# A change to a kernel

A Trainium2 kernel in raw Bass. Each change is traced through the code before it is run; then its result is given, and at the end why.

## The inputs

From the reference program:

~~~python
kernel_name = 'mk_adj_preln_d2_adj_r2_7c07cb'
~~~

The reference program's inputs, by name, type and shape:

~~~text
x: float32 [128, 128, 256]
adj: int32 [128, 128, 128]
L0_gnn_attn_w: float32 [3, 512]
L0_gnn_attn_b: float32 [3]
L0_gnn_W1: float32 [3, 256, 1024]
L0_gnn_b1: float32 [3, 1024]
L0_gnn_W2: float32 [3, 1024, 256]
L0_gnn_b2: float32 [3, 256]
L0_gnn_g1: float32 [3, 256]
L0_gnn_beta1: float32 [3, 256]
L0_gnn_g2: float32 [3, 256]
L0_gnn_beta2: float32 [3, 256]
L1_gnn_W: float32 [256, 256]
L1_gnn_a1: float32 [256, 1]
L1_gnn_a2: float32 [256, 1]
~~~

## The kernel

This version passes the check below. Parts that the changes do not touch are left out, as marked.

~~~python
from contextlib import ExitStack
import concourse.bass as bass
from concourse import mybir
ALU = mybir.AluOpType
ACT = mybir.ActivationFunctionType
AX_X = mybir.AxisListType.X
F32 = mybir.dt.float32
F16 = mybir.dt.float16
BF16 = mybir.dt.bfloat16
I32 = mybir.dt.int32
P = 128
EPS = 1e-5
SLOPE = 0.2
BIG = float(2.0 ** 100)
WSCALE = 64.0
LEAST = -3.0e38
GB = 4
SLOTS = 4
FIRST = -3
def graph_networks_kernel(nc, x, adj, attn_w, attn_b, W1, b1, W2, b2, g1, beta1, g2, beta2,
                          L1_W, L1_a1, L1_a2, out):
    B, NODES, D = x.shape
    L = attn_w.shape[0]
    F = W1.shape[2]
    assert NODES == P and D == 2 * P and F % P == 0 and B % (GB * SLOTS) == 0
    KD = D // P
    MF = F // P
    T = GB * P
    PER = L * SLOTS
    ITERS = B // (GB * SLOTS)
    STAGES = ITERS * PER
# ... lines 32 to 38 stand in the diff
        return it * (SLOTS * per) + (s * per + upto)
    def has(it, k):
        return not isinstance(it, int) or 0 <= it * PER + k < STAGES
    def has_group(it, s):
        return not isinstance(it, int) or 0 <= it * SLOTS + s < GROUPS
    def layer(k):
        return (k % PER) // SLOTS
    def l1_of(k):
        return (k - LAG1) // 3, (k - LAG1) % 3
    def apart(eng):
        eng.sem_inc(carrier, 1)
# ... lines 50 to 57 left out
    with ExitStack() as ctx:
        def sb(name, shape, dt=F32):
            return ctx.enter_context(nc.sbuf_tensor(name, [P] + shape, dt))
        def bank(name):
            return ctx.enter_context(nc.psum_tensor(name, [P, T], F32))
        def sem(name):
            return ctx.enter_context(nc.semaphore(name))
        psH = [bank(f"psH{i}") for i in range(2)]
        psY = [bank(f"psY{i}") for i in range(2)]
        psG = [bank(f"psG{i}") for i in range(2)]
        psT0 = bank("psT0")
# ... lines 69 to 73 left out
        b1col = sb("b1col", [L, MF])
        b1raw = sb("b1raw", [L, MF])
# ... lines 76 to 78 left out
        rows = sb("rows", [L, 6, D])
        abias = sb("abias", [L, 1])
        l1w = sb("l1w", [KD, D])
# ... lines 82 to 88 stand in the diff
        adjt = sb("adjt", [GB, P])
        xs = [sb(f"xs{i}", [GB, D]) for i in range(SLOTS)]
        x1 = [sb(f"x1_{i}", [GB, D]) for i in range(SLOTS)]
        mask0 = [sb(f"mask0_{i}", [GB, P], BF16) for i in range(SLOTS)]
        scol = [sb(f"scol{i}", [2 * GB]) for i in range(SLOTS)]
        junk = sb("junk", [2 * GB, D], BF16)
        vv = sb("vv", [GB, P])
        e1 = sb("e1", [GB, P])
# ... lines 97 to 102 stand in the diff
        mv1 = sb("mv1", [GB, 2])
        ln1 = sb("ln1", [4, GB])
        rb = [sb(f"rb{i}", [GB, D]) for i in range(2)]
# ... lines 106 to 108 left out
        ghi = sb("ghi", [MF, T], F16)
        glo = sb("glo", [MF, T], F16)
        rr = sb("rr", [GB, D])
        st2 = sb("st2", [GB, 6])
        mv2 = sb("mv2", [GB, 2])
        ln2 = sb("ln2", [4, GB])
        st0 = sb("st0", [GB, 6])
        mv0 = sb("mv0", [GB, 2])
        ln0 = sb("ln0", [4, GB])
        adj1 = sb("adj1", [GB, P], I32)
        mask1 = sb("mask1", [GB, P], BF16)
        st3 = sb("st3", [GB, 6])
        mv3 = sb("mv3", [GB, 2])
        ln3 = sb("ln3", [4, GB])
        hl = sb("hl", [GB, D])
        lscol = sb("lscol", [2 * GB])
        lv = sb("lv", [GB, P])
        le1 = sb("le1", [GB, P])
# ... lines 127 to 132 stand in the diff
        b2row = ea[:, 0:L, :]
        ob = [sb(f"ob{i}", [GB, D]) for i in range(2)]
        stage_w = [g[:].rearrange("p a b -> p (a b)").bitcast(F32) for g in (ghi, glo)]
# ... lines 136 to 141 left out
        out_st = [sem(f"out_st{i}") for i in range(2)]
        made = sem("made")
# ... lines 144 to 152 left out
        p_stats = sem("p_stats")
        p_small = sem("p_small")
        relu_ok = sem("relu_ok")
        mask0_ok = sem("mask0_ok")
        score_cols = sem("score_cols")
        sj_ps = sem("sj_ps")
        masked = sem("masked")
        soft_small = sem("soft_small")
        exps = sem("exps")
        probs = sem("probs")
        pt_ps = sem("pt_ps")
        pt_ok = sem("pt_ok")
        agg_ps = sem("agg_ps")
        y_ok = sem("y_ok")
        ln1_small = sem("ln1_small")
        n_ok = sem("n_ok")
        nt_ps = sem("nt_ps")
        h_hi = sem("h_hi")
        h_lo = sem("h_lo")
        rb_ok = sem("rb_ok")
        ffn1_ps = sem("ffn1_ps")
        gelu_ok = sem("gelu_ok")
        g_hi = sem("g_hi")
        g_ok = sem("g_ok")
        ffn2_ps = sem("ffn2_ps")
        r_ok = sem("r_ok")
        ln2_stats = sem("ln2_stats")
        ln2_small = sem("ln2_small")
        n2_ok = sem("n2_ok")
        x_ok = sem("x_ok")
        x1_ok = sem("x1_ok")
        l_stats = sem("l_stats")
        l_small = sem("l_small")
        l_relu = sem("l_relu")
        mask1_ok = sem("mask1_ok")
        l_cols = sem("l_cols")
        l_sj = sem("l_sj")
        l_masked = sem("l_masked")
        l_soft = sem("l_soft")
        l_exps = sem("l_exps")
        l_probs = sem("l_probs")
# ... lines 194 to 199 stand in the diff
        l_out = sem("l_out")
        x_dram = x.rearrange("(g b) n d -> n g b d", b=GB)
        out_dram = out.rearrange("(g b) n d -> n g b d", b=GB)
        adj_dram = adj.rearrange("(g b) i j -> i g b j", b=GB)
        CONSTS = 10 * L + 3
        def grp(dram, it, s):
            return dram[:, bass.ds(it * SLOTS + s, 1), :, :].rearrange("n g b d -> n (g b) d")
        def flat(t):
            return t.rearrange("p b d -> p (b d)")
        block = ctx.enter_context(nc.Block())
        @block.sync
        def _(sp):
# ... lines 212 to 239 left out
            with nc.allow_non_contiguous_dma(reason="a small constant"):
                for i, a in enumerate((L1_a1, L1_a2)):
                    sp.dma_start(l1a[:, :, i:i + 1], a.rearrange("(k p) o -> p k o", p=P)).then_inc(consts_in, 16)
            piece(0)
            piece(1)
            def window(it, k):
                if has(it, k + 4) and layer(k + 4) == 0:
                    load_group(it, (k + 4) // PER * SLOTS + (k + 4) % PER)
                if isinstance(it, int) and it == 0 and FIRST <= k < FIRST + L - 1:
                    piece(2 * (k - FIRST) + 2)
                    piece(2 * (k - FIRST) + 3)
                if has(it, k) and layer(k) == 2:
                    s = k % SLOTS
                    if not isinstance(it, int) or it >= 1:
                        sp.wait_ge(l_out, group(it, s - SLOTS, 2, 2))
# ... lines 255 to 270 stand in the diff
        @block.tensor
        def _(pe):
            def hidden_bias(l):
# ... lines 274 to 284 left out
            def folded_scores():
# ... lines 286 to 290 left out
                last.then_inc(uu_ps, 1)
            def score_rows(cols, done):
                for b in range(GB):
                    last = pe.matmul(psT0[:, b * P:(b + 1) * P], cols[:, b:b + 1].broadcast_to((P, P)),
                                     ident[:], start=True, stop=True)
                last.then_inc(done, 1)
            def turn_probs(src, done):
                for b in range(GB):
                    last = pe.transpose(psT1[:, b * P:(b + 1) * P], src[:, b, :], ident[:])
# ... lines 300 to 308 stand in the diff
                        last.then_inc(done, 1)
            def ffn1(it, k, m):
                l, h = layer(k), k % 2
                if m == 0:
                    pe.wait_ge(h_lo, stage(it, k, 2, 2))
                    if isinstance(it, int) and it == 0 and k % SLOTS == 0:
                        pe.wait_ge(w_ok, 2 * l + 2)
                if m >= 2:
                    pe.wait_ge(gelu_ok, stage(it, k, MF, m - 1))
                n = 0
                for c in range(KD):
                    for w, t in ((w1h, hth), (w1h, htl), (w1l, hth)):
                        last = pe.matmul(psH[m % 2][:], w[:, l, c, m * P:(m + 1) * P], t[h][:, c, :],
# ... lines 322 to 341 stand in the diff
                q, phase = l1_of(k)
# ... lines 343 to 392 stand in the diff
            def scale_piece(n):
                l = n // 2
                act.wait_ge(stage_in[n % 2], 16 * (l + 1))
                if n % 2 == 0:
                    act.wait_ge(b1_ps, l + 1)
                    for c in range(KD):
                        w = stage_w[0][:, c * F:(c + 1) * F]
                        last = act.activation(w, w, ACT.Copy, scale=g1s[:, l, c:c + 1])
                else:
                    last = act.activation(stage_w[1], stage_w[1], ACT.Copy, scale=WSCALE)
                last.then_inc(scaled, 1)
            def norm(dst, src, ln, func):
                for b in range(GB):
                    last = act.activation(dst[:, b, :], src[:, b, :], func,
                                          bias=ln[:, 3, b:b + 1], scale=ln[:, 1, b:b + 1])
                return last
            def two_exps(v, s, ea_, eb_):
                for b in range(GB):
                    act.activation(ea_[:, b, :], v[:, b, :], ACT.Exp, bias=s[:, 4, b:b + 1])
                for b in range(GB):
                    last = act.activation(eb_[:, b, :], v[:, b, :], ACT.Exp, bias=s[:, 6, b:b + 1], scale=SLOPE)
                return last
            def gelu(it, k, m):
                act.wait_ge(ffn1_ps, stage(it, k, MF, m + 1))
                if has(it, k - 1) or m >= 3:
                    act.wait_ge(g_ok, stage(it, k, MF, m - 2))
# ... lines 419 to 425 stand in the diff
            def window(it, k):
                q, phase = l1_of(k)
                l1 = has_group(it, q)
                if isinstance(it, int) and it == 0 and FIRST < k < FIRST + L:
                    scale_piece(2 * (k - FIRST))
# ... lines 431 to 469 stand in the diff
        @block.vector
        def _(dve):
# ... lines 472 to 479 left out
            def hidden_bias(l):
                dve.wait_ge(b1_ps, l + 1)
                dve.tensor_tensor(b1col[:, l, :], psH[0][:, 0:MF], b1raw[:, l, :], ALU.add).then_inc(b1_ok, 1)
            def stats(src, st, lo, hi):
                for b in range(lo, hi):
                    last = dve.bn_stats(st[:, b, :], src[:, b, :])
                return last
            def mean_var(st, mv):
                apart(dve)
                for b in range(GB):
                    last = dve.bn_aggr(mv[:, b, :], st[:, b, :])
                return last
            def dot_scores(src, wj, wi, cols):
                for h, w in enumerate((wj, wi)):
                    for b in range(GB):
                        last = dve.tensor_tensor_reduce(junk[:, h * GB + b, :], src[:, b, :], w, 1.0, 0.0,
                                                        ALU.mult, ALU.add, cols[:, h * GB + b:h * GB + b + 1])
                return last
            def mask_rows(mask, v, s):
                apart(dve)
                for b in range(GB):
                    last = dve.tensor_tensor_reduce(v[:, b, :], psT0[:, b * P:(b + 1) * P], mask[:, b, :], 1.0,
                                                    LEAST, ALU.add, ALU.max, s[:, 0, b:b + 1])
                return last
            def gelu_parts(it, k, m):
                n = (k * MF + m) % 3
                dve.wait_ge(gelu_ok, stage(it, k, MF, m + 1))
# ... lines 507 to 525 stand in the diff
            dve.tensor_copy(uu[:].rearrange("p a d -> p (a d)"), psH[1][:]).then_inc(uu_ok, 1)
            split_piece(0)
            split_piece(1)
            def window(it, k):
                q, phase = l1_of(k)
                l1 = has_group(it, q)
                if isinstance(it, int) and it == 0 and FIRST < k < FIRST + L:
# ... lines 533 to 639 stand in the diff
            pool.memset(ident[:], 0.0).then_inc(zeroed, 1)
# ... lines 641 to 653 stand in the diff
                pool.wait_ge(s, at(1))
                pool.tensor_tensor(ln[:, 1, :], ln[:, 0, :], mhalf[:], ALU.pow).then_inc(s, 1)
                pool.wait_ge(s, at(2))
                pool.tensor_tensor(ln[:, 2, :], mv[:, :, 0], ln[:, 1, :], ALU.mult).then_inc(s, 1)
                pool.wait_ge(s, at(3))
                apart(pool)
                pool.tensor_scalar(ln[:, 3, :], ln[:, 2, :], -1.0, None, ALU.mult).then_inc(s, 1)
            def shifts(t, c, s, at):
                pool.tensor_tensor(t[:, 1, :], t[:, 0, :], c, ALU.add).then_inc(s, 1)
                pool.wait_ge(s, at(1))
                apart(pool)
                pool.tensor_scalar(t[:, 2, :], t[:, 1, :], SLOPE, None, ALU.mult).then_inc(s, 1)
                pool.tensor_scalar(t[:, 1, :], t[:, 1, :], 0.0, 1.0 - SLOPE, ALU.max, ALU.mult).then_inc(s, 1)
                pool.tensor_scalar(t[:, 5, :], c, SLOPE, None, ALU.mult).then_inc(s, 1)
                pool.wait_ge(s, at(4))
                pool.tensor_tensor(t[:, 3, :], t[:, 1, :], t[:, 2, :], ALU.add).then_inc(s, 1)
                pool.wait_ge(s, at(5))
                pool.tensor_tensor(t[:, 4, :], c, t[:, 3, :], ALU.subtract).then_inc(s, 1)
                pool.tensor_tensor(t[:, 6, :], t[:, 5, :], t[:, 3, :], ALU.subtract).then_inc(s, 1)
# ... lines 673 to 687 stand in the diff
                    pool.wait_ge(n2_ok, stage(it, k - 1, 1, 1))
                    pool.tensor_tensor(rr[:], rr[:], rows[:, l, 2:3, :].broadcast_to((P, GB, D)),
                                       ALU.mult).then_inc(x_ok, 1)
                    pool.wait_ge(x_ok, stage(it, k - 1, 2, 1))
                    dst = rr if last_layer else xs[s]
                    pool.tensor_tensor(dst[:], rr[:], rows[:, l, 3:4, :].broadcast_to((P, GB, D)),
                                       ALU.add).then_inc(x_ok, 1)
                    if last_layer:
                        g = (k - 1) // PER * SLOTS + s
# ... lines 697 to 708 stand in the diff
                    apart(pool)
                    pool.tensor_copy(adjt[:], adjin[:]).then_inc(mask0_ok, 1)
                    pool.wait_ge(mask0_ok, group(it, g, 3, 1))
                    pool.tensor_tensor(adjt[:], adjt[:], ident[:].rearrange("p (a j) -> p a j", a=1)
                                       .broadcast_to((P, GB, P)), ALU.add).then_inc(mask0_ok, 1)
                    pool.wait_ge(mask0_ok, group(it, g, 3, 2))
                    apart(pool)
                    pool.tensor_scalar(mask0[g % SLOTS][:], adjt[:], 0.0, -BIG, ALU.is_le, ALU.mult).then_inc(mask0_ok, 1)
                if l1 and phase == 0:
# ... lines 718 to 746 stand in the diff
_OUTS = [((128, 128, 256), 'float32')]
def kernel(**inputs):
# ... lines 749 to 765 left out
~~~

## The check

Each version is built for the chip and then run in the instruction-level simulator with its race detector on. The run must end, and the outputs must be finite and agree with the reference within bounds. A version can fail by a data race, a semaphore race, a deadlock, NaN or inf, wrong values, a read of memory that it has not written, or a refusal by the build. The simulator fills memory that was never written with NaN and refuses most reads of bytes that still belong to an earlier tile. The race detector takes semaphore waits and drains, with what follows from them, as order. Queue order serves between TensorE's matmuls and transposes, except in the row-tile case below; on another engine it does not order a compute instruction's write after an earlier compute instruction's read, whatever the distance. It also counts as data races, when nothing orders them, two engines on one PSUM bank and 32-partition quadrant, reads included; two matmuls from different row tiles of one tiling mode into one bank and quadrant; and two Pool instructions in which different Q7 cores both read or both write the same 16 partitions, the cores being counted from each operand's start partition. A wait on an engine's compute instruction covers its earlier compute instructions. Most reads of SBUF or PSUM bytes last written under another tensor's name are refused, padding included.

## Change 1, to the kernel above

~~~diff
--- before.py
+++ after.py
@@ -32,7 +32,7 @@
     GROUPS = ITERS * SLOTS
     LAG1 = PER - 2
     assert L == 3 and ITERS >= 3
-    LAST = 3 * (GROUPS - 1) + LAG1 + 2
+    LAST = 3 * GROUPS + LAG1
     def stage(it, k, per, upto):
         return it * (PER * per) + (k * per + upto)
     def group(it, s, per, upto):
@@ -82,7 +82,6 @@
         l1a = sb("l1a", [KD, 2])
         uu = sb("uu", [2, D])
         ident = sb("ident", [P])
-        onescol = sb("onescol", [2])
         mhalf = sb("mhalf", [GB])
         xin = sb("xin", [GB, D])
         adjin = sb("adjin", [GB, P], I32)
@@ -97,6 +96,7 @@
         e2 = sb("e2", [GB, P])
         pts = sb("pts", [GB, P])
         sm = sb("sm", [8, GB])
+        rsum = sb("rsum", [GB])
         rinv = sb("rinv", [GB])
         yb = sb("yb", [GB, D])
         st1 = sb("st1", [GB, 6])
@@ -127,6 +127,7 @@
         le2 = sb("le2", [GB, P])
         lpts = sb("lpts", [GB, P])
         lsm = sb("lsm", [8, GB])
+        lrsum = sb("lrsum", [GB])
         lrinv = sb("lrinv", [GB])
         hp = sb("hp", [GB, D])
         ea = sb("ea", [GB, D])
@@ -194,6 +195,7 @@
         l_pt = sem("l_pt")
         l_pt_ok = sem("l_pt_ok")
         l_agg = sem("l_agg")
+        l_recip = sem("l_recip")
         l_hp = sem("l_hp")
         l_min = sem("l_min")
         l_ea = sem("l_ea")
@@ -255,16 +257,16 @@
                     apart(sp)
                     sp.dma_start(x1[s][:], grp(x_dram, it, s)).then_inc(res_in[s], 16)
                 q, phase = l1_of(k)
+                if phase == 0 and has_group(it, q - 1):
+                    sp.wait_ge(l_out, group(it, q - 1, 2, 2))
+                    apart(sp)
+                    sp.dma_start(grp(out_dram, it, q - 1), ob[(q - 1) % 2][:]).then_inc(out_st[(q - 1) % 2], 16)
                 if has_group(it, q):
                     if phase == 0:
                         if not isinstance(it, int) or it * SLOTS + q >= 1:
                             sp.wait_ge(mask1_ok, group(it, q, 1, 0))
                         apart(sp)
                         sp.dma_start(adj1[:], grp(adj_dram, it, q)).then_inc(adj1_in, 16)
-                    if phase == 2:
-                        sp.wait_ge(l_out, group(it, q, 2, 2))
-                        apart(sp)
-                        sp.dma_start(grp(out_dram, it, q), ob[q % 2][:]).then_inc(out_st[q % 2], 16)
             walk(sp, window)
             for o in out_st:
                 sp.wait_ge(o, 16 * (GROUPS // 2))
@@ -300,9 +302,6 @@
                 last.then_inc(done, 1)
             def aggregate(pt, vals, done):
                 for b in range(GB):
-                    last = pe.matmul(psT0[:, b:b + 1], pt[:, b, :], onescol[:, 0:1], start=True, stop=True)
-                last.then_inc(done, 1)
-                for b in range(GB):
                     last = pe.matmul(psG[b // 2][:, b % 2 * D:(b % 2 + 1) * D], pt[:, b, :], vals[:, b, :],
                                      start=True, stop=True)
                     if b % 2:
@@ -322,20 +321,20 @@
                                          start=(n == 0), stop=(n == 3 * KD - 1))
                         n += 1
                 last.then_inc(ffn1_ps, 1)
-            def ffn2(it, k, b):
+            def ffn2(it, k, c):
                 l = layer(k)
-                if b % 2 == 0 and has(it, k - 1):
-                    pe.wait_ge(r_ok, stage(it, k - 1, 2, b // 2 + 1))
-                for c in range(MF):
-                    if b == 0:
-                        pe.wait_ge(g_ok, stage(it, k, MF, c + 1))
+                if c == 0 and has(it, k - 1):
+                    pe.wait_ge(r_ok, stage(it, k - 1, 2, 2))
+                pe.wait_ge(g_ok, stage(it, k, MF, c + 1))
+                for b in range(GB):
                     for n, (g, w) in enumerate(((ghi, w2h), (ghi, w2l), (glo, w2h))):
                         last = pe.matmul(psY[b // 2][:, b % 2 * D:(b % 2 + 1) * D],
                                          g[:, c, b * P:(b + 1) * P], w[:, l, c, :],
-                                         start=(c == 0 and n == 0), stop=(c == MF - 1 and n == 2))
-                if b % 2:
-                    last.then_inc(ffn2_ps, 1)
-            pe.wait_ge(made, 2)
+                                         start=(c == 0 and n == 0 and b % 2 == 0),
+                                         stop=(c == MF - 1 and n == 2), skip_group_check=True)
+                    if c == MF - 1 and b % 2:
+                        last.then_inc(ffn2_ps, 1)
+            pe.wait_ge(made, 1)
             hidden_bias(0)
             folded_scores()
             def window(it, k):
@@ -343,50 +342,53 @@
                 l1 = has_group(it, q)
                 if isinstance(it, int) and it == 0 and FIRST < k < FIRST + L:
                     hidden_bias(k - FIRST)
-                for step in range(MF + GB):
-                    if step == 0 and has(it, k + 1):
+                for step in range(MF):
+                    if has(it, k):
+                        ffn1(it, k, step)
+                    if step == 0 and l1 and phase == 1:
+                        if has(it, k):
+                            pe.wait_ge(h_lo, stage(it, k, 2, 1))
+                        pe.wait_ge(l_cols, group(it, q, 1, 1))
+                        score_rows(lscol, l_sj)
+                    if step == 1 and has(it, k + 1):
                         pe.wait_ge(probs, stage(it, k + 1, 1, 1))
                         turn_probs(e1, pt_ps)
-                    if has(it, k):
-                        if step < MF:
-                            ffn1(it, k, step)
-                        else:
-                            ffn2(it, k, step - MF)
-                    if step == 1 and has(it, k + 1):
+                    if step == 2 and has(it, k + 2):
+                        if l1 and phase == 1:
+                            pe.wait_ge(l_masked, group(it, q, 1, 1))
+                        elif has(it, k):
+                            pe.wait_ge(h_lo, stage(it, k, 2, 1))
+                        pe.wait_ge(score_cols, stage(it, k + 2, 1, 1))
+                        score_rows(scol[(k + 2) % SLOTS], sj_ps)
+                    if step == 2 and has(it, k + 1):
                         pe.wait_ge(pt_ok, stage(it, k + 1, 1, 1))
-                        if k % 3 == (LAG1 + 3) % 3 and has_group(it, l1_of(k - 1)[0]):
-                            pe.wait_ge(l_hp, group(it, l1_of(k - 1)[0], 3, 3))
+                        if phase == 0 and has_group(it, q - 1):
+                            pe.wait_ge(l_hp, group(it, q - 1, 2, 2))
                         aggregate(pts, xs[(k + 1) % SLOTS], agg_ps)
                     if step == 3 and l1 and phase == 2:
                         pe.wait_ge(l_probs, group(it, q, 1, 1))
                         turn_probs(le1, l_pt)
-                    if step == 4 and l1 and phase == 1:
+                    if step == 5 and l1 and phase == 2:
                         if has(it, k + 1):
-                            pe.wait_ge(y_ok, stage(it, k + 1, 5, 1))
-                        pe.wait_ge(l_cols, group(it, q, 1, 1))
-                        score_rows(lscol, l_sj)
-                    if step == 4 and l1 and phase == 2:
-                        if has(it, k + 1):
-                            pe.wait_ge(y_ok, stage(it, k + 1, 5, 3))
+                            pe.wait_ge(y_ok, stage(it, k + 1, 4, 2))
                         pe.wait_ge(l_pt_ok, group(it, q, 1, 1))
                         aggregate(lpts, hl, l_agg)
                     if step == 6 and has(it, k + 1):
                         pe.wait_ge(n_ok, stage(it, k + 1, 1, 1))
-                        if l1 and phase == 1:
+                        if has(it, k + 2):
+                            pe.wait_ge(masked, stage(it, k + 2, 1, 1))
+                        elif l1 and phase == 1:
                             pe.wait_ge(l_masked, group(it, q, 1, 1))
                         if l1 and phase == 2:
-                            pe.wait_ge(l_hp, group(it, q, 3, 1))
+                            pe.wait_ge(l_pt_ok, group(it, q, 1, 1))
                         for c, ps in enumerate((psT0, psT1)):
                             for b in range(GB):
                                 last = pe.transpose(ps[:, b * P:(b + 1) * P], yb[:, b, c * P:(c + 1) * P], ident[:])
                             last.then_inc(nt_ps, 1)
-                    if step == 7 and has(it, k + 2):
-                        if has(it, k + 1):
-                            pe.wait_ge(h_lo, stage(it, k + 1, 2, 1))
-                        elif l1 and phase == 1:
-                            pe.wait_ge(l_masked, group(it, q, 1, 1))
-                        pe.wait_ge(score_cols, stage(it, k + 2, 1, 1))
-                        score_rows(scol[(k + 2) % SLOTS], sj_ps)
+                    if step < 2 and has(it, k - 1):
+                        ffn2(it, k - 1, MF - 2 + step)
+                    if step >= 2 and has(it, k):
+                        ffn2(it, k, step - 2)
             walk(pe, window)
         @block.scalar
         def _(act):
@@ -419,7 +421,7 @@
                 n = (k * MF + m) % 3
                 act.activation(gf[n][:], psH[m % 2][:], ACT.Gelu, bias=b1col[:, layer(k), m:m + 1],
                                scale=1.0 / WSCALE).then_inc(gelu_ok, 1)
-            act.wait_ge(made, 4)
+            act.wait_ge(made, 3)
             act.wait_ge(b1_ps, 1)
             scale_piece(0)
             scale_piece(1)
@@ -431,39 +433,39 @@
                     scale_piece(2 * (k - FIRST) + 1)
                 if isinstance(it, int) and it == 0 and k == 0:
                     act.wait_ge(b1_ok, L)
-                for step in range(MF + GB):
-                    if step == 0 and has(it, k + 1):
+                for step in range(MF):
+                    if has(it, k):
+                        gelu(it, k, step)
+                    if step == 1 and has(it, k + 1):
                         act.wait_ge(pt_ps, stage(it, k + 1, 1, 1))
                         act.activation(flat(pts[:]), psT1[:], ACT.Copy).then_inc(pt_ok, 1)
-                    if step < MF and has(it, k):
-                        gelu(it, k, step)
-                    if step == 1 and has(it, k - 1):
-                        act.wait_ge(ln2_small, stage(it, k - 1, 4, 4))
-                        norm(rr, rr, ln2, ACT.Identity).then_inc(n2_ok, 1)
-                    if step == 2 and has(it, k + 3) and layer(k + 3) == 0:
-                        g = (k + 3) // PER * SLOTS + (k + 3) % PER
-                        act.wait_ge(p_small, group(it, g, 4, 4))
-                        norm(xs[g % SLOTS], xin, ln0, ACT.Relu).then_inc(relu_ok, 1)
-                    if step == 3 and l1 and phase == 0:
+                    if step == 2 and l1 and phase == 0:
                         act.wait_ge(l_small, group(it, q, 4, 4))
                         norm(hl, x1[q % SLOTS], ln3, ACT.Relu).then_inc(l_relu, 1)
                     if step == 3 and l1 and phase == 2:
                         act.wait_ge(l_pt, group(it, q, 1, 1))
                         act.activation(flat(lpts[:]), psT1[:], ACT.Copy).then_inc(l_pt_ok, 1)
+                    if step == 4 and has(it, k - 1):
+                        act.wait_ge(ln2_small, stage(it, k - 1, 4, 4))
+                        norm(rr, rr, ln2, ACT.Identity).then_inc(n2_ok, 1)
                     if step == 5 and has(it, k + 1):
                         act.wait_ge(ln1_small, stage(it, k + 1, 4, 4))
                         norm(yb, yb, ln1, ACT.Identity).then_inc(n_ok, 1)
+                    if step == 6 and has(it, k + 3) and layer(k + 3) == 0:
+                        g = (k + 3) // PER * SLOTS + (k + 3) % PER
+                        act.wait_ge(p_small, group(it, g, 4, 4))
+                        norm(xs[g % SLOTS], xin, ln0, ACT.Relu).then_inc(relu_ok, 1)
                     if step == 6 and has(it, k + 1):
                         for c, ps in enumerate((psT0, psT1)):
                             act.wait_ge(nt_ps, stage(it, k + 1, 2, c + 1))
                             act.activation(hth[(k + 1) % 2][:, c, :], ps[:], ACT.Copy).then_inc(h_hi, 1)
-                    if step == MF + 1 and has(it, k + 2):
+                    if step == 7 and has(it, k + 2):
                         act.wait_ge(soft_small, stage(it, k + 2, 8, 8))
                         two_exps(vv, sm, e1, e2).then_inc(exps, 1)
-                    if step == MF + 1 and l1 and phase == 1:
+                    if step == 7 and l1 and phase == 1:
                         act.wait_ge(l_soft, group(it, q, 7, 7))
                         two_exps(lv, lsm, le1, le2).then_inc(l_exps, 1)
-                    if step == MF + 1 and l1 and phase == 2:
+                    if step == 7 and l1 and phase == 2:
                         act.wait_ge(l_min, group(it, q, 1, 1))
                         act.activation(ea[:], ea[:], ACT.Exp).then_inc(l_ea, 1)
             walk(act, window)
@@ -507,19 +509,30 @@
                 dve.tensor_copy(ghi[:, m, :], gf[n][:]).then_inc(g_hi, 1)
                 dve.wait_ge(g_hi, stage(it, k, MF, m + 1))
                 dve.tensor_tensor(glo[:, m, :], gf[n][:], ghi[:, m, :], ALU.subtract).then_inc(g_ok, 1)
-            def residual(it, k, pr):
-                dve.wait_ge(ffn2_ps, stage(it, k, 2, pr + 1))
+            def residual(it, k):
                 dve.wait_ge(rb_ok, stage(it, k, 2, 2))
-                if pr == 0 and has(it, k - 1):
+                if has(it, k - 1):
                     dve.wait_ge(x_ok, stage(it, k - 1, 2, 2))
                     if layer(k - 1) == 2:
                         dve.wait_ge(x1_ok, group(it, (k - 1) // PER * SLOTS + (k - 1) % SLOTS, 1, 1))
-                dst = flat(rr[:, 2 * pr:2 * pr + 2, :])
-                dve.scalar_tensor_tensor(out=dst, in0=psY[pr][:], scalar=1.0 / WSCALE,
-                                         in1=flat(rb[k % 2][:, 2 * pr:2 * pr + 2, :]),
-                                         op0=ALU.mult, op1=ALU.add).then_inc(r_ok, 1)
-                dve.wait_ge(r_ok, stage(it, k, 2, pr + 1))
-                stats(rr, st2, 2 * pr, 2 * pr + 2).then_inc(ln2_stats, 1)
+                for pr in range(2):
+                    dve.wait_ge(ffn2_ps, stage(it, k, 2, pr + 1))
+                    dst = flat(rr[:, 2 * pr:2 * pr + 2, :])
+                    dve.scalar_tensor_tensor(out=dst, in0=psY[pr][:], scalar=1.0 / WSCALE,
+                                             in1=flat(rb[k % 2][:, 2 * pr:2 * pr + 2, :]),
+                                             op0=ALU.mult, op1=ALU.add).then_inc(r_ok, 1)
+                for pr in range(2):
+                    dve.wait_ge(r_ok, stage(it, k, 2, pr + 1))
+                    last = stats(rr, st2, 2 * pr, 2 * pr + 2)
+                last.then_inc(ln2_stats, 1)
+                dve.wait_ge(ln2_stats, stage(it, k, 2, 1))
+                mean_var(st2, mv2).then_inc(ln2_stats, 1)
+            def probabilities(ea_, eb_, sums):
+                for b in range(GB):
+                    last = dve.scalar_tensor_tensor(out=ea_[:, b, :], in0=ea_[:, b, :], scalar=1.0,
+                                                    in1=eb_[:, b, :], op0=ALU.mult, op1=ALU.max,
+                                                    accum_out=sums[:, b:b + 1])
+                return last
             dve.wait_ge(consts_in, 16 * CONSTS)
             hidden_bias(0)
             dve.wait_ge(uu_ps, 1)
@@ -533,107 +546,102 @@
                     hidden_bias(k - FIRST)
                     split_piece(2 * (k - FIRST))
                     split_piece(2 * (k - FIRST) + 1)
-                for step in range(MF + GB):
-                    if step == 0 and has(it, k - 1):
-                        residual(it, k - 1, 1)
-                        dve.wait_ge(ln2_stats, stage(it, k - 1, 3, 2))
-                        mean_var(st2, mv2).then_inc(ln2_stats, 1)
-                    if step == 1 and has(it, k + 3) and layer(k + 3) == 0:
+                for step in range(MF):
+                    if step == 0 and has(it, k + 1):
+                        dve.wait_ge(exps, stage(it, k + 1, 1, 1))
+                        probabilities(e1, e2, rsum).then_inc(probs, 1)
+                    if step == 0 and l1 and phase == 2:
+                        dve.wait_ge(l_exps, group(it, q, 1, 1))
+                        probabilities(le1, le2, lrsum).then_inc(l_probs, 1)
+                    if step == 0 and has(it, k + 2):
+                        n = k + 2
+                        if layer(n) == 0:
+                            dve.wait_ge(relu_ok, group(it, n // PER * SLOTS + n % PER, 1, 1))
+                        else:
+                            dve.wait_ge(x_ok, stage(it, n - 4, 2, 2))
+                        if has(it, n - 1):
+                            dve.wait_ge(score_cols, stage(it, n - 1, 1, 1))
+                        if has_group(it, q - (phase == 0)):
+                            dve.wait_ge(l_cols, group(it, q - (phase == 0), 1, 1))
+                        dot_scores(xs[n % SLOTS], rows[:, layer(n), 5, :], rows[:, layer(n), 4, :],
+                                   scol[n % SLOTS]).then_inc(score_cols, 1)
+                    if step == 1 and l1 and phase == 0:
+                        dve.wait_ge(x1_ok, group(it, q, 1, 1))
+                        stats(x1[q % SLOTS], st3, 0, GB).then_inc(l_stats, 1)
+                        dve.wait_ge(l_stats, group(it, q, 2, 1))
+                        mean_var(st3, mv3).then_inc(l_stats, 1)
+                    if step == 1 and l1 and phase == 1:
+                        dve.wait_ge(l_sj, group(it, q, 1, 1))
+                        dve.wait_ge(mask1_ok, group(it, q, 1, 1))
+                        mask_rows(mask1, lv, lsm).then_inc(l_masked, 1)
+                    if step == 2 and has(it, k - 1):
+                        residual(it, k - 1)
+                    if step == 3 and has(it, k + 2):
+                        dve.wait_ge(sj_ps, stage(it, k + 2, 1, 1))
+                        if layer(k + 2) == 0:
+                            g = (k + 2) // PER * SLOTS + (k + 2) % PER
+                            dve.wait_ge(mask0_ok, group(it, g, 3, 3))
+                        mask_rows(mask0[(k + 2) % SLOTS], vv, sm).then_inc(masked, 1)
+                    if step == 3 and has(it, k + 1):
+                        s = (k + 1) % SLOTS
+                        dve.wait_ge(probs, stage(it, k + 1, 1, 1))
+                        dve.reciprocal(rinv[:], rsum[:]).then_inc(y_ok, 1)
+                        dve.wait_ge(y_ok, stage(it, k + 1, 4, 1))
+                        if has(it, k):
+                            dve.wait_ge(rb_ok, stage(it, k, 2, 1))
+                        for b in range(GB):
+                            if b % 2 == 0:
+                                dve.wait_ge(agg_ps, stage(it, k + 1, 2, 1 + b // 2))
+                            last = dve.scalar_tensor_tensor(
+                                out=yb[:, b, :], in0=psG[b // 2][:, b % 2 * D:(b % 2 + 1) * D],
+                                scalar=rinv[:, b:b + 1], in1=xs[s][:, b, :], op0=ALU.mult, op1=ALU.add)
+                        last.then_inc(y_ok, 1)
+                        dve.wait_ge(y_ok, stage(it, k + 1, 4, 2))
+                        stats(yb, st1, 0, GB).then_inc(y_ok, 1)
+                        dve.wait_ge(y_ok, stage(it, k + 1, 4, 3))
+                        mean_var(st1, mv1).then_inc(y_ok, 1)
+                    if step == 4 and l1 and phase == 0:
+                        if has(it, k + 2):
+                            dve.wait_ge(score_cols, stage(it, k + 2, 1, 1))
+                        elif has_group(it, q - 1):
+                            dve.wait_ge(l_cols, group(it, q - 1, 1, 1))
+                        dve.wait_ge(l_relu, group(it, q, 1, 1))
+                        dot_scores(hl, uu[:, 1, :], uu[:, 0, :], lscol).then_inc(l_cols, 1)
+                    if step == 5 and has(it, k + 3) and layer(k + 3) == 0:
                         g = (k + 3) // PER * SLOTS + (k + 3) % PER
                         dve.wait_ge(x_in, group(it, g, 16, 16))
                         stats(xin, st0, 0, GB).then_inc(p_stats, 1)
                         dve.wait_ge(p_stats, group(it, g, 2, 1))
                         mean_var(st0, mv0).then_inc(p_stats, 1)
-                    if step == 2 and l1 and phase == 0:
-                        dve.wait_ge(x1_ok, group(it, q, 1, 1))
-                        stats(x1[q % SLOTS], st3, 0, GB).then_inc(l_stats, 1)
-                        dve.wait_ge(l_stats, group(it, q, 2, 1))
-                        mean_var(st3, mv3).then_inc(l_stats, 1)
-                    if step < MF and has(it, k):
-                        gelu_parts(it, k, step)
-                    if step == 2 and has(it, k + 1):
-                        s = (k + 1) % SLOTS
-                        dve.wait_ge(agg_ps, stage(it, k + 1, 3, 1))
-                        dve.reciprocal(rinv[:], psT0[:, 0:GB]).then_inc(y_ok, 1)
-                        dve.wait_ge(y_ok, stage(it, k + 1, 5, 1))
-                        if has(it, k):
-                            dve.wait_ge(rb_ok, stage(it, k, 2, 1))
+                    if step == 5 and l1 and phase == 2:
+                        dve.wait_ge(l_probs, group(it, q, 1, 1))
+                        dve.reciprocal(lrinv[:], lrsum[:]).then_inc(l_recip, 1)
+                        dve.wait_ge(l_recip, group(it, q, 1, 1))
                         for b in range(GB):
                             if b % 2 == 0:
-                                dve.wait_ge(agg_ps, stage(it, k + 1, 3, 2 + b // 2))
-                            last = dve.scalar_tensor_tensor(
-                                out=yb[:, b, :], in0=psG[b // 2][:, b % 2 * D:(b % 2 + 1) * D],
-                                scalar=rinv[:, b:b + 1], in1=xs[s][:, b, :], op0=ALU.mult, op1=ALU.add)
-                            if b % 2:
-                                last.then_inc(y_ok, 1)
-                        dve.wait_ge(y_ok, stage(it, k + 1, 5, 3))
-                        stats(yb, st1, 0, GB).then_inc(y_ok, 1)
-                        dve.wait_ge(y_ok, stage(it, k + 1, 5, 4))
-                        mean_var(st1, mv1).then_inc(y_ok, 1)
-                    if step == 4 and has(it, k + 3):
-                        s = (k + 3) % SLOTS
-                        if layer(k + 3) == 0:
-                            g = (k + 3) // PER * SLOTS + (k + 3) % PER
-                            dve.wait_ge(relu_ok, group(it, g, 1, 1))
-                        else:
-                            dve.wait_ge(x_ok, stage(it, k - 1, 2, 2))
-                        if has(it, k + 2):
-                            dve.wait_ge(score_cols, stage(it, k + 2, 1, 1))
-                        if has_group(it, l1_of(k)[0] - (phase == 0)) :
-                            dve.wait_ge(l_cols, group(it, l1_of(k)[0] - (phase == 0), 1, 1))
-                        lay = layer(k + 3)
-                        dot_scores(xs[s], rows[:, lay, 5, :], rows[:, lay, 4, :], scol[s]).then_inc(score_cols, 1)
-                    if step == 5 and l1 and phase == 0:
-                        if has(it, k + 3):
-                            dve.wait_ge(score_cols, stage(it, k + 3, 1, 1))
-                        elif has_group(it, q - 1):
-                            dve.wait_ge(l_cols, group(it, q - 1, 1, 1))
-                        dve.wait_ge(l_relu, group(it, q, 1, 1))
-                        dot_scores(hl, uu[:, 1, :], uu[:, 0, :], lscol).then_inc(l_cols, 1)
-                    if step == 5 and l1 and phase == 1:
-                        dve.wait_ge(l_sj, group(it, q, 1, 1))
-                        dve.wait_ge(mask1_ok, group(it, q, 1, 1))
-                        mask_rows(mask1, lv, lsm).then_inc(l_masked, 1)
-                    if step == 5 and l1 and phase == 2:
-                        dve.wait_ge(l_agg, group(it, q, 3, 1))
-                        dve.reciprocal(lrinv[:], psT0[:, 0:GB]).then_inc(l_hp, 1)
-                        dve.wait_ge(l_hp, group(it, q, 3, 1))
-                        for b in range(GB):
-                            if b % 2 == 0:
-                                dve.wait_ge(l_agg, group(it, q, 3, 2 + b // 2))
+                                dve.wait_ge(l_agg, group(it, q, 2, 1 + b // 2))
                             last = dve.tensor_scalar(hp[:, b, :], psG[b // 2][:, b % 2 * D:(b % 2 + 1) * D],
                                                      lrinv[:, b:b + 1], None, ALU.mult)
                             if b % 2:
                                 last.then_inc(l_hp, 1)
-                    if step == 6 and has(it, k + 1):
+                        dve.wait_ge(l_hp, group(it, q, 2, 2))
+                        if not isinstance(it, int) or it * SLOTS + q >= 2:
+                            dve.wait_ge(out_st[q % 2], it * (16 * SLOTS // 2) + 16 * (q // 2))
+                        dve.scalar_tensor_tensor(out=flat(ob[q % 2][:]), in0=flat(hp[:]), scalar=0.0,
+                                                 in1=flat(x1[q % SLOTS][:]), op0=ALU.max, op1=ALU.add).then_inc(l_out, 1)
+                    if step == 1 and phase == 0 and has_group(it, q - 1):
+                        dve.wait_ge(l_out, group(it, q - 1, 2, 1))
+                        dve.wait_ge(l_ea, group(it, q - 1, 1, 1))
+                        o = flat(ob[(q - 1) % 2][:])
+                        dve.scalar_tensor_tensor(out=o, in0=flat(ea[:]), scalar=-1.0,
+                                                 in1=o, op0=ALU.add, op1=ALU.add).then_inc(l_out, 1)
+                    if step == 7 and has(it, k + 1):
                         for c, ps in enumerate((psT0, psT1)):
                             dve.wait_ge(h_hi, stage(it, k + 1, 2, c + 1))
                             dve.tensor_tensor(htl[(k + 1) % 2][:, c, :], ps[:], hth[(k + 1) % 2][:, c, :],
                                               ALU.subtract).then_inc(h_lo, 1)
-                    if step == MF and has(it, k + 2):
-                        dve.wait_ge(sj_ps, stage(it, k + 2, 1, 1))
-                        if layer(k + 2) == 0:
-                            g = (k + 2) // PER * SLOTS + (k + 2) % PER
-                            dve.wait_ge(mask0_ok, group(it, g, 3, 3))
-                        mask_rows(mask0[(k + 2) % SLOTS], vv, sm).then_inc(masked, 1)
-                    if step == MF + 1 and l1 and phase == 2:
-                        dve.wait_ge(l_hp, group(it, q, 3, 3))
-                        if not isinstance(it, int) or it * SLOTS + q >= 2:
-                            dve.wait_ge(out_st[q % 2], it * (16 * SLOTS // 2) + 16 * (q // 2))
-                        dve.scalar_tensor_tensor(out=flat(ob[q % 2][:]), in0=flat(hp[:]), scalar=0.0,
-                                                 in1=flat(x1[q % SLOTS][:]), op0=ALU.max, op1=ALU.add).then_inc(l_out, 1)
-                        dve.wait_ge(l_out, group(it, q, 2, 1))
-                        dve.wait_ge(l_ea, group(it, q, 1, 1))
-                        dve.scalar_tensor_tensor(out=flat(ob[q % 2][:]), in0=flat(ea[:]), scalar=-1.0,
-                                                 in1=flat(ob[q % 2][:]), op0=ALU.add, op1=ALU.add).then_inc(l_out, 1)
-                    if step == MF + 2 and has(it, k):
-                        residual(it, k, 0)
-                    if step == MF + 3 and has(it, k + 2):
-                        dve.wait_ge(exps, stage(it, k + 2, 1, 1))
-                        dve.tensor_tensor(flat(e1[:]), flat(e1[:]), flat(e2[:]), ALU.max).then_inc(probs, 1)
-                    if step == MF + 3 and l1 and phase == 1:
-                        dve.wait_ge(l_exps, group(it, q, 1, 1))
-                        dve.tensor_tensor(flat(le1[:]), flat(le1[:]), flat(le2[:]), ALU.max).then_inc(l_probs, 1)
+                    if has(it, k):
+                        gelu_parts(it, k, step)
             walk(dve, window)
         @block.gpsimd
         def _(pool):
@@ -641,13 +649,12 @@
             pool.wait_ge(zeroed, 1)
             pool.affine_select(out=ident[:], in_=ident[:], compare_op=ALU.not_equal, fill=1.0, base=0,
                                pattern=[[-1, P]], channel_multiplier=1).then_inc(made, 1)
-            pool.memset(onescol[:], 1.0).then_inc(made, 1)
             pool.memset(mhalf[:], -0.5).then_inc(made, 1)
             pool.wait_ge(consts_in, 16 * CONSTS)
             apart(pool)
             pool.tensor_scalar(g1s[:], g1col[:], WSCALE, None, ALU.mult).then_inc(made, 1)
             pool.tensor_tensor(rows[:, :, 1, :], rows[:, :, 1, :], b2row, ALU.add).then_inc(made, 1)
-            pool.wait_ge(made, 5)
+            pool.wait_ge(made, 4)
             def inverse_std(mv, ln, s, at):
                 apart(pool)
                 pool.tensor_scalar(ln[:, 0, :], mv[:, :, 1], EPS, None, ALU.add).then_inc(s, 1)
@@ -673,15 +680,26 @@
             def window(it, k):
                 q, phase = l1_of(k)
                 l1 = has_group(it, q)
+                if l1 and phase == 0:
+                    pool.wait_ge(l_stats, group(it, q, 2, 2))
+                    inverse_std(mv3, ln3, l_small, lambda j: group(it, q, 4, j))
+                if l1 and phase == 1:
+                    pool.wait_ge(l_masked, group(it, q, 1, 1))
+                    shifts(lsm, lscol[:, GB:2 * GB], l_soft, lambda j: group(it, q, 7, j))
                 if has(it, k - 1):
-                    pool.wait_ge(ln2_stats, stage(it, k - 1, 3, 3))
+                    pool.wait_ge(ln2_stats, stage(it, k - 1, 2, 2))
                     inverse_std(mv2, ln2, ln2_small, lambda j: stage(it, k - 1, 4, j))
-                if has(it, k + 3) and layer(k + 3) == 0:
-                    g = (k + 3) // PER * SLOTS + (k + 3) % PER
-                    pool.wait_ge(p_stats, group(it, g, 2, 2))
-                    if not isinstance(it, int) or it * SLOTS + g >= 1:
-                        pool.wait_ge(relu_ok, group(it, g, 1, 0))
-                    inverse_std(mv0, ln0, p_small, lambda j: group(it, g, 4, j))
+                if has(it, k + 2):
+                    s = (k + 2) % SLOTS
+                    pool.wait_ge(masked, stage(it, k + 2, 1, 1))
+                    apart(pool)
+                    pool.tensor_scalar(sm[:, 7, :], scol[s][:, GB:2 * GB], abias[:, layer(k + 2), 0:1], None,
+                                       ALU.add).then_inc(soft_small, 1)
+                    pool.wait_ge(soft_small, stage(it, k + 2, 8, 1))
+                    shifts(sm, sm[:, 7, :], soft_small, lambda j: stage(it, k + 2, 8, 1 + j))
+                if has(it, k + 1):
+                    pool.wait_ge(y_ok, stage(it, k + 1, 4, 4))
+                    inverse_std(mv1, ln1, ln1_small, lambda j: stage(it, k + 1, 4, j))
                 if has(it, k - 1):
                     l, s = layer(k - 1), (k - 1) % SLOTS
                     last_layer = l == L - 1
@@ -697,12 +715,24 @@
                         pool.wait_ge(x_ok, stage(it, k - 1, 2, 2))
                         pool.wait_ge(res_in[s], (it + (k - 1) // PER) * 16 + 16)
                         pool.tensor_tensor(x1[s][:], x1[s][:], rr[:], ALU.add).then_inc(x1_ok, 1)
-                if l1 and phase == 0:
-                    pool.wait_ge(l_stats, group(it, q, 2, 2))
-                    inverse_std(mv3, ln3, l_small, lambda j: group(it, q, 4, j))
+                if has(it, k + 3) and layer(k + 3) == 0:
+                    g = (k + 3) // PER * SLOTS + (k + 3) % PER
+                    pool.wait_ge(p_stats, group(it, g, 2, 2))
+                    if not isinstance(it, int) or it * SLOTS + g >= 1:
+                        pool.wait_ge(relu_ok, group(it, g, 1, 0))
+                    inverse_std(mv0, ln0, p_small, lambda j: group(it, g, 4, j))
+                if l1 and phase == 2:
+                    pool.wait_ge(l_hp, group(it, q, 2, 2))
+                    apart(pool)
+                    pool.tensor_scalar(ea[:], hp[:], 0.0, None, ALU.min).then_inc(l_min, 1)
                 if has(it, k + 1):
-                    pool.wait_ge(y_ok, stage(it, k + 1, 5, 5))
-                    inverse_std(mv1, ln1, ln1_small, lambda j: stage(it, k + 1, 4, j))
+                    l, h = layer(k + 1), (k + 1) % 2
+                    pool.wait_ge(n_ok, stage(it, k + 1, 1, 1))
+                    pool.tensor_tensor(rb[h][:], yb[:], rows[:, l, 0:1, :].broadcast_to((P, GB, D)),
+                                       ALU.mult).then_inc(rb_ok, 1)
+                    pool.wait_ge(rb_ok, stage(it, k + 1, 2, 1))
+                    pool.tensor_tensor(rb[h][:], rb[h][:], rows[:, l, 1:2, :].broadcast_to((P, GB, D)),
+                                       ALU.add).then_inc(rb_ok, 1)
                 if has(it, k + 3) and layer(k + 3) == 0:
                     g = (k + 3) // PER * SLOTS + (k + 3) % PER
                     pool.wait_ge(adj_in, group(it, g, 16, 16))
@@ -718,29 +748,6 @@
                     pool.wait_ge(adj1_in, group(it, q, 16, 16))
                     apart(pool)
                     pool.tensor_scalar(mask1[:], adj1[:], 0.0, -BIG, ALU.is_equal, ALU.mult).then_inc(mask1_ok, 1)
-                if l1 and phase == 1:
-                    pool.wait_ge(l_masked, group(it, q, 1, 1))
-                    shifts(lsm, lscol[:, GB:2 * GB], l_soft, lambda j: group(it, q, 7, j))
-                if l1 and phase == 2:
-                    pool.wait_ge(l_hp, group(it, q, 3, 3))
-                    apart(pool)
-                    pool.tensor_scalar(ea[:], hp[:], 0.0, None, ALU.min).then_inc(l_min, 1)
-                if has(it, k + 1):
-                    l, h = layer(k + 1), (k + 1) % 2
-                    pool.wait_ge(n_ok, stage(it, k + 1, 1, 1))
-                    pool.tensor_tensor(rb[h][:], yb[:], rows[:, l, 0:1, :].broadcast_to((P, GB, D)),
-                                       ALU.mult).then_inc(rb_ok, 1)
-                    pool.wait_ge(rb_ok, stage(it, k + 1, 2, 1))
-                    pool.tensor_tensor(rb[h][:], rb[h][:], rows[:, l, 1:2, :].broadcast_to((P, GB, D)),
-                                       ALU.add).then_inc(rb_ok, 1)
-                if has(it, k + 2):
-                    s = (k + 2) % SLOTS
-                    pool.wait_ge(masked, stage(it, k + 2, 1, 1))
-                    apart(pool)
-                    pool.tensor_scalar(sm[:, 7, :], scol[s][:, GB:2 * GB], abias[:, layer(k + 2), 0:1], None,
-                                       ALU.add).then_inc(soft_small, 1)
-                    pool.wait_ge(soft_small, stage(it, k + 2, 8, 1))
-                    shifts(sm, sm[:, 7, :], soft_small, lambda j: stage(it, k + 2, 8, 1 + j))
             walk(pool, window)
 _INS = ['x', 'adj', 'L0_gnn_attn_w', 'L0_gnn_attn_b', 'L0_gnn_W1', 'L0_gnn_b1', 'L0_gnn_W2', 'L0_gnn_b2',
         'L0_gnn_g1', 'L0_gnn_beta1', 'L0_gnn_g2', 'L0_gnn_beta2', 'L1_gnn_W', 'L1_gnn_a1', 'L1_gnn_a2']
~~~

### Trace

1. Hunks, in order.
- LAST goes from 3*(GROUPS-1)+LAG1+2 to 3*GROUPS+LAG1.
- `onescol` is removed; `rsum`, `lrsum` and semaphore `l_recip` are added.
- SP stores `ob` of group q-1 in phase 0 instead of q in phase 2.
- `aggregate` loses its row-sum matmuls into psT0.
- PE `ffn2` goes from per-b to per-c, and the window goes from MF+GB steps to MF; the last two chunks of stage k-1 run in steps 0 and 1 of window k. Touches psH, psY, psT0, psT1, psG, ghi, glo.
- ACT steps are moved, and gelu comes first in each step.
- DVE gets `probabilities` with accum_out, `residual` whole, steps moved, `gelu_parts` last in each step; y_ok goes from 5 to 4 per stage, l_hp and ln2_stats from 3 to 2.
- Pool drops one memset (`made` 5 to 4) and reorders its blocks.

2. Numbers. The output is (128,128,256), so D=256, KD=2, B=128, ITERS=8, PER=12, STAGES=96, GROUPS=32, LAG1=10. Old LAST is 105, new LAST is 106. At k=106, q=32 and phase=0, so has_group(32) is false and has_group(31) is true: the extra window does the last `l_out` and store. The body of `walk` is left out. MF is not printed directly, but step 7 score rows preceding the old `step == MF` mask, and the new steps 6 and 7, indicate MF=8.

3. Counts. y_ok: reciprocal, `last` of the four yb rows, stats, mean_var, which is 4, matching `stage(it, k + 1, 4, 4)` on Pool. agg_ps: only on odd b, 2, matching `1 + b // 2`. ln2_stats: 2, matching `stage(it, k - 1, 2, 2)`. `made`: affine_select 1, mhalf 2, g1s 3, rows 4; PE needs ident (1), ACT needs g1s (3), Pool waits 4. All agree.

4. Is ffn2's accumulation right with two column halves in one bank? For psY[0], b=0, c=0, n=0 has start=True and clears the bank's bits. Then b=1 at c=0 has start=False onto columns 256..511, whose bits are clear, so it overwrites. From c=1 on, both add. The PSUM page of the Trainium skill names this idiom: first_mm only on the first matmul in the bank, with groups on disjoint columns. The values are right. psY reuse: c==0 waits `r_ok, stage(it, k - 1, 2, 2)`, so both residual reads are done.

5. Is ghi[:, m] overwritten before PE reads it? `gelu_parts(k, 0)` waits gelu_ok(k,1), whose ACT instruction waited ffn1_ps(k,1). On PE that follows ffn2(k-1,0..5), issued in steps 2 to 7 of window k-1. For m=6, ffn1_ps(k,7) comes in step 6, after ffn2(k-1,6) in step 0. For m=7 the same holds with step 7 after step 1. Ordered.

6. psT0. Step 0 of phase 1 waits h_lo(k,1) and l_cols. Step 2 waits l_masked or h_lo(k,1), plus score_cols(k+2). Step 6 waits masked(k+2). At k=-1 step 2 has neither l1 nor has(k), but score_cols of stage 1 is incremented on DVE after mask_rows of stage 0, and a wait on an engine's compute instruction covers its earlier compute instructions. Ordered. psT1: turn_probs(k+1) follows ffn1(k,0)'s wait on h_lo(k,2); le1's turn follows the pt_ok wait; the transposes follow both pt_ok and, in phase 2, l_pt_ok. psG: phase 0 waits l_hp(q-1,2), and step 5 waits y_ok(k+1,2). In the tail, k=99 has no has(k+1), but l_probs of its group is a later DVE instruction than l_hp of the previous group.

7. psH. The writer is ffn1(k,m) into `psH[m % 2]`, the reader is ACT's gelu(k,m). ffn1's waits are: m==0, `h_lo, stage(it, k, 2, 2)` (and w_ok in the first trip); m>=2, `gelu_ok, stage(it, k, MF, m - 1)`; m==1, none. So two banks are reused across the stage boundary: ffn1(k,0) over gelu(k-1,6) in psH[0], and ffn1(k,1) over gelu(k-1,7) in psH[1]. Before the change, ffn2(k-1,b=0) waited g_ok for every c up to 8 before window k began, which covered both. That block has moved; what covers them now?

8. psH[0] at k=1. ffn1(1,0) waits h_lo >= 4. DVE issues that increment in step 7 of window 0, after gelu_parts(0,6) at the end of step 6, which waited gelu_ok >= 7. The seventh gelu_ok is gelu(0,6). So ffn1(1,0) is ordered after the read of psH[0].

9. psH[1] at k=1. PE's sequence from the end of window 0: ffn1(0,7) (waits gelu_ok >= 6, writes psH[1], increments ffn1_ps to 8), ffn2(0,5) (waits g_ok >= 6). Window 1, step 0: ffn1(1,0) (h_lo >= 4), then ffn2(0, MF-2+0 = 6) with `g_ok, stage(it, 0, 8, 7)`, g_ok >= 7. Step 1: ffn1(1,1) with m=1, no wait, writing psH[1] with start=True. The turn_probs wait on probs comes after it, as does ffn2(0,7) with g_ok >= 8.
ACT in window 0, step 7: gelu(0,7) waits ffn1_ps >= 8, reads `psH[1]`, increments gelu_ok to 8.
Does anything PE has waited on imply gelu_ok = 8? g_ok = 7 comes from gelu_parts(0,6), which needs gelu_ok 7. h_lo = 4 comes from DVE step 7, printed before `gelu_parts(it, k, step)` of that step, so before the wait for gelu_ok 8; its own wait h_hi(1,2) is met by ACT's step 6 copy, before gelu(0,7) in ACT order.

10. Could another wait close it in some other window? In phase 1, step 0 also waits l_cols(q), which DVE issues in step 4 of window k-1, too early. hidden_bias runs only for k=-2 and -1. w_ok at k=0, 4, 8 concerns weights split in the early windows. At k=50, ffn1(50,1) has h_lo(50,2), g_ok(49,7) and, being in phase 1, l_cols(13), none implying gelu(49,7). So every stage boundary from k=1 to k=95 lacks the edge. PE queue order orders only PE against itself, not ACT.

11. Does something stop the run before k=1? Window 0: PE step 2 needs score_cols(2) (DVE step 0) and pt_ok(1) (ACT step 1, after probs in DVE step 0); DVE step 3 needs sj_ps(2) and agg_ps(1), both from PE step 2; Pool's soft and ln1 blocks follow DVE step 3; ACT step 5 follows ln1_small; PE step 6 follows n_ok and masked; DVE step 7 follows h_hi. No cycle appears. For k>=1, r_ok(k-1) needs ffn2_ps from PE step 1 and comes in DVE step 2; also acyclic.

12. New operands: `rsum` is fully written by accum_out before the reciprocal waits probs(k+1). The in-place e1 follows exps, and ACT's next write of e1 follows its own pt_ps wait. `o` is written by the first l_out and waited for before the second. These are legal SBUF operands for DVE.

13. Weighing. The arithmetic, counts and progress look sound. One fault stands: PE's ffn1(k,1) overwrites psH[1] with no semaphore path from ACT's gelu(k-1,7) read of that same bank and all its quadrants. The time gap of ffn2(k-1,5), ffn1(k,0) and ffn2(k-1,6) may keep values right, but between PE and ACT the detector takes only waits and drains, with what follows from them, as order. The forecast is a data race on psH[1], first met at window 1.

Verdict before the run: it fails with a data race (chance of passing: 6 in 100).

### Result

The version failed with a data race.

~~~text
PsumBankConflict: PSUM bank conflict (core 0): PE WRITE(psH1) and the earlier Activation READ(psH1) both use PSUM bank 1, partitions 0-31, and nothing orders them: the earlier instruction is Activation instruction #63 and engine PE is only synchronized with Activation instructions through #62.
Prior Instruction I-7775 : ACT Activation wait:S[g_ok]>=5 out=[dt.float32@gf1_set:[[512, 128], [1, 512]]] in=[dt.float32@psH1_set:[[512, 128], [1, 512]], dt.float32@b1col_set+7:[[24, 128], [1, 1]], 0.015625, 0] func=ActivationFunctionType.Gelu  update:S[gelu_ok]++1
Current Instruction I-669 :  PE Matmult out=[dt.float32@psH1_set:[[512, 128], [1, 512]]] in=[dt.float16@hth1_set:[[1024, 128], [1, 512]], dt.float16@w1h_set+128:[[6144, 128], [1, 128]]] start_tensor_calc=True stop_tensor_calc=False tile_size=(128, 128) tile_position=(0, 0) 
~~~

## Trying a fix

Steps 7 and 9 found this fault. The Activation read of psH1 is `gelu(0,7)`, #63; the PE write is `ffn1(1,1)`, and #62 is how far PE is synchronized. The m=1 matmuls need `gelu_ok` to cover the previous stage's last chunk.

~~~diff
--- before.py
+++ after.py
@@ -313,5 +313,5 @@
                     if isinstance(it, int) and it == 0 and k % SLOTS == 0:
                         pe.wait_ge(w_ok, 2 * l + 2)
-                if m >= 2:
+                if m >= 2 or (m == 1 and has(it, k - 1)):
                     pe.wait_ge(gelu_ok, stage(it, k, MF, m - 1))
                 n = 0
~~~

At m=1 the wait becomes `gelu_ok >= MF * k`, which counts `gelu(k-1, 7)`; bank psH0 is already covered through `h_lo`. No count changes. ACT runs that gelu first in step 7, needing only `ffn1_ps` and older `g_ok`, so no cycle appears. The remaining risk is a second fault in windows after 1, which the first run never reached; the orders of psT0, psG, psY, `e1`, `ob` and `x1` look closed, so a pass is likely. Chance of passing: 84 in 100.

The patched version passed the check.

The run confirms that the m=1 wait closes the race and that no second fault shows in the simulator; the patched version was not run on a chip. The patch cures the fault: it waits for exactly the read that `ffn1(k,1)` overwrites, at every stage boundary. It gives up only the unsafe overlap of those matmuls with `gelu(k-1,7)`, and keeps the rest of the change.

## Why change 1 failed

The check states the rule: two engines on one PSUM bank and quadrant need an order, reads included. Before the change, `ffn2` at b == 0 waited for `g_ok` of all eight chunks ahead of the next stage's `ffn1`, so every gelu had finished. The moved chunks 6 and 7 each follow that step's `ffn1`.

A chip is exposed too: the Trainium skill's page on PSUM says a TensorE write colliding with a ScalarE read raises `PSUM_COLLISION` and spoils the read. Whether the two really overlap in time was not run.

The trace in hindsight. Step 9 decided it, naming the bank, both instructions and the insufficient g_ok = 7 and h_lo = 4. Recounted and holding: 3*31+12 = 105 and 3*32+10 = 106 in step 2. Step 2 inferred MF=8 from step numbers; the `b1col` stride of 24 = 3*8 settles it. The body of `walk` was left out, and step 2 said so. Step 12 tested accum_out for coverage only and did not ask whether it sums the max results; the patched version, which passes with it, settles this for the simulator.

To carry over. When a consumer's last chunks are moved past the next stage's first writes, list which waits guarded each buffer that is reused across the stage boundary, and test every buffer index, including one exempted by a condition such as `m >= 2`.
